# A change to a kernel

A Trainium2 kernel in Tile. Each change is traced through the code before it is run; then its result is given, and at the end why.

## The inputs

From the reference program:

~~~python
kernel_name = 'mk_gnn_preln_d1_gnn_r8_fca230'
_drawn_inputs = setup_inputs
def setup_inputs(seed: int=0):
    np.random.seed(seed)
    _w = jnp.asarray
    def _rec_inputs():
        import jax
        import jax.numpy as jnp
        _gk = jax.random.key(seed)
        x = -0.000202 + 1 * jax.random.normal(jax.random.fold_in(_gk, 1), (6250, 64), jnp.float32)
        _s = jax.random.randint(jax.random.fold_in(_gk, 2), (100000,), 0, 6250, jnp.int32)
        _d = jax.random.randint(jax.random.fold_in(_gk, 3), (100000,), 0, 6250, jnp.int32)
        _loop = jnp.arange(6250, dtype=jnp.int32)
        src = jnp.concatenate([_s, _d, _loop])
        dst = jnp.concatenate([_d, _s, _loop])
        _o = jnp.argsort(dst, stable=True)
        src = src[_o]
        dst = dst[_o]
        edge_attr_64 = -5.16925e-05 + 1.00005 * jax.random.normal(jax.random.fold_in(_gk, 11), (206250, 64), jnp.float32)
        return (x, src, dst, edge_attr_64)
    x, src, dst, edge_attr_64 = _rec_inputs()
    def _L0_gnn_setup():
        import jax, jax.numpy as jnp
        import numpy as np
        N_NODES = 12500
        N_EDGES = 200000
        D = 64
        key = jax.random.key(seed)
        ks = jax.random.split(key, 7)
        x = jax.random.normal(ks[0], (N_NODES, D), dtype=jnp.float32)
        edge_index = jax.random.randint(ks[1], (2, N_EDGES), 0, N_NODES, dtype=jnp.int64)
        edge_attr = jax.random.normal(ks[2], (N_EDGES, D), dtype=jnp.float32)
        s = 1.0 / np.sqrt(D)
        W1 = jax.random.normal(ks[3], (D, D), dtype=jnp.float32) * s
        b1 = jnp.zeros((D,), dtype=jnp.float32)
        W2 = jax.random.normal(ks[4], (D, D), dtype=jnp.float32) * s
        b2 = jnp.zeros((D,), dtype=jnp.float32)
        return {'x': x, 'edge_index': edge_index, 'edge_attr': edge_attr, 'W1': W1, 'b1': b1, 'W2': W2, 'b2': b2}
    _L0_gnn_all = _L0_gnn_setup()
    _L0_gnn_in = {k: v for k, v in _L0_gnn_all.items() if k in ('W1', 'b1', 'W2', 'b2')}
    del _L0_gnn_all
    return {'x': x, 'src': src, 'dst': dst, 'edge_attr_64': edge_attr_64, 'L0_gnn_W1': _L0_gnn_in['W1'], 'L0_gnn_b1': _L0_gnn_in['b1'], 'L0_gnn_W2': _L0_gnn_in['W2'], 'L0_gnn_b2': _L0_gnn_in['b2']}
def setup_inputs(seed=0):
    import zlib
    import numpy as np
    out = dict(_drawn_inputs(seed))
    spreads = {'L0_gnn_b1': (0.0, 0.8), 'L0_gnn_b2': (0.0, 0.8)}
    factors = {}
    for name, (base, spread) in spreads.items():
        noise = np.random.default_rng([zlib.crc32(name.encode()), seed]).standard_normal(out[name].shape)
        drawn = base * np.exp(spread * noise) if base else spread * noise
        out[name] = jnp.asarray(drawn.astype(out[name].dtype))
    for name, factor in factors.items():
        out[name] = (out[name] * factor).astype(out[name].dtype)
    return out
~~~

## The kernel

This version passes the check below.

~~~python
from contextlib import ExitStack
import concourse.bass as bass
import concourse.tile as tile
from concourse import mybir
from concourse.bass import ds
from concourse.masks import make_identity
from concourse._compat import with_exitstack
F32 = mybir.dt.float32
I32 = mybir.dt.int32
I16 = mybir.dt.int16
BF16 = mybir.dt.bfloat16
F16 = mybir.dt.float16
AF = mybir.ActivationFunctionType
ALU = mybir.AluOpType
AX = mybir.AxisListType
DVE = mybir.EngineType.DVE
N, E, D = 6250, 206250, 64
P = 128
G = 6
GE = P * G
NG = E // GE
TE = E - NG * GE
TP, TG = 71, 6
assert TP * TG == TE
TJ = 3
TD = TJ * P - (TE - P)
C = NG * G
CT = TJ + 1
CP = C + G
W = 32
WB = 512
R = 4
NB = N // (P * R)
TN = N - NB * P * R
EPS = 1e-5
LOOK = 12
AHEAD = 9
LAG = 2
AB = 4
RV = 16
H = 3
PP, RR = 112, 56
NP = PP * RR
assert (PP - 1) * RR < N <= NP
LASTR = N - (PP - 1) * RR
PARTS, BB = 28, 2
assert PARTS * BB == RR
S = 32
Q = PARTS * S // P
XC = 14
RAW = 5
F0 = RAW
KS = (NG + 1 - F0) // 2
assert F0 + 2 * KS == NG + 1
SETS = 3
assert KS % SETS == 0
NCH = KS // SETS
CC = SETS * 2 * H
ROUND = 1.5 * 2 ** 23
BIAS, STEP = 4096, 512
CHECKS = [NG // 4, NG // 2, 3 * NG // 4, NG - 6]
READY = [min(NG, -(-E * P * R * (c + 1) // (N * GE)) + 1) for c in range(NB)]
@with_exitstack
def kernel_body(
    ctx: ExitStack,
    tc: tile.TileContext,
    x: bass.AP,
    src_main: bass.AP,
    src_tail: bass.AP,
    dst_main: bass.AP,
    dst_tail: bass.AP,
    edge_attr: bass.AP,
    w1: bass.AP,
    b1: bass.AP,
    w2: bass.AP,
    b2: bass.AP,
    out: bass.AP,
):
    nc = tc.nc
    ctx.enter_context(tc.manual_schedule())
    const = ctx.enter_context(tc.tile_pool(name="const", bufs=1))
    edge = ctx.enter_context(tc.tile_pool(name="edge", bufs=LOOK))
    work = ctx.enter_context(tc.tile_pool(name="work", bufs=2))
    rank = ctx.enter_context(tc.tile_pool(name="rank", bufs=2))
    dram = ctx.enter_context(tc.tile_pool(name="dram", bufs=1, space=bass.MemoryType.DRAM))
    psum = ctx.enter_context(tc.tile_pool(name="psum", bufs=2, space=bass.MemoryType.PSUM))
    src_sb = const.tile([P, CP], I32, name="src_sb")
    dst_sb = const.tile([P, CP], I32, name="dst_sb")
    FIRST = (F0 + 2 * 2 * SETS) * G
    nc.sync.dma_start(out=src_sb[:, :FIRST], in_=src_main[:, :FIRST])
    ln_stack = ExitStack()
    lnp = ln_stack.enter_context(tc.tile_pool(name="ln", bufs=2))
    x_sb = lnp.tile([PP, RR, D], F32, name="x_sb", bufs=1)
    eps_sb = const.tile([P, 1], F32, name="eps_sb")
    nc.vector.memset(eps_sb, EPS)
    low = PP // 32 * 32
    nc.vector.memset(x_sb[low:PP, LASTR:].rearrange("p r d -> p (r d)"), 0.0)
    for r in range(0, RR, XC):
        nc.sync.dma_start(
            out=x_sb[:PP - 1, r:r + XC].rearrange("p r d -> p (r d)"),
            in_=x[:(PP - 1) * RR, :].rearrange("(p r) d -> p r d", r=RR)[:, r:r + XC].rearrange("p r d -> p (r d)"),
        )
        if r == 0:
            nc.sync.dma_start(out=x_sb[PP - 1:, :LASTR].rearrange("p r d -> p (r d)"),
                              in_=x[(PP - 1) * RR:, :].rearrange("(p r) d -> p (r d)", r=LASTR))
    nc.scalar.dma_start(out=src_sb[:, FIRST:C], in_=src_main[:, FIRST:])
    warm = const.tile([P, 1], F32, name="warm")
    nc.scalar.activation(warm, eps_sb, AF.Sqrt)
    def tail_load(t_sb, tail):
        flat = tail.rearrange("p j -> (p j)")
        nc.scalar.dma_start(out=t_sb[:, CP - CT:CP - 1], in_=flat[:TJ * P].rearrange("(p j) -> p j", j=TJ))
        nc.scalar.dma_start(out=t_sb[:, CP - 1:], in_=flat[TE - P:].rearrange("(p j) -> p j", j=1))
    nc.vector.memset(src_sb[:, C:CP - CT], 0.0)
    nc.vector.memset(dst_sb[:, C:CP - CT], 0.0)
    tail_load(src_sb, src_tail)
    nc.scalar.dma_start(out=dst_sb[:, :C], in_=dst_main)
    tail_load(dst_sb, dst_tail)
    w1_sb = const.tile([P, D], F32, name="w1_sb")
    w2_sb = const.tile([D, D], F32, name="w2_sb")
    b1_sb = const.tile([D, 1], F32, name="b1_sb")
    b2_sb = const.tile([P, D], F32, name="b2_sb")
    ident = lnp.tile([P, P], F32, name="ident", bufs=1)
    make_identity(nc, ident)
    slots = const.tile([P, WB], F32, name="slots")
    nc.gpsimd.iota(slots, pattern=[[1, WB]], base=1, channel_multiplier=0,
                   allow_small_or_imprecise_dtypes=True)
    ones = const.tile([P, P], F32, name="ones")
    nc.vector.memset(ones, 1.0)
    from0 = const.tile([P, S], F32, name="from0")
    nc.gpsimd.iota(from0, pattern=[[1, S]], base=0, channel_multiplier=0, allow_small_or_imprecise_dtypes=True)
    ident_b = const.tile([P, P], BF16, name="ident_b")
    nc.vector.tensor_copy(ident_b, ident)
    ones_b = const.tile([P, P], BF16, name="ones_b")
    nc.vector.memset(ones_b, 1.0)
    upper = const.tile([P, P], BF16, name="upper")
    nc.gpsimd.affine_select(out=upper, in_=ones_b, compare_op=ALU.is_gt, fill=0.0, base=0,
                            pattern=[[1, P]], channel_multiplier=-1)
    ids = const.tile([P, Q], F32, name="ids")
    for j in range(P // S):
        nc.gpsimd.iota(ids[j * S:(j + 1) * S], pattern=[[STEP * (P // S), Q]], base=BIAS + STEP * j,
                       channel_multiplier=1, allow_small_or_imprecise_dtypes=True)
    nodes_of = const.tile([P, BB], F32, name="nodes_of")
    nc.gpsimd.iota(nodes_of, pattern=[[PP, BB]], base=1, channel_multiplier=1, allow_small_or_imprecise_dtypes=True)
    hp = const.tile([PP, RR, 3, D], BF16, name="hp")
    h_rows = dram.tile([NP, D], F32, name="h_rows")
    z = const.tile([P, N + W], F32, name="z")
    nc.vector.memset(z[D:], 0.0)
    nc.vector.memset(z[:D, N:], 0.0)
    def attr_load(ea, g):
        if g < NG:
            nc.sync.dma_start(out=ea.rearrange("p j d -> p (j d)"),
                              in_=edge_attr[g * GE:(g + 1) * GE, :].rearrange("(p j) d -> p (j d)", j=G))
        else:
            nc.sync.dma_start(out=ea[:, G - CT:G - 1].rearrange("p j d -> p (j d)"),
                              in_=edge_attr[C * P:(C + TJ) * P, :].rearrange("(p j) d -> p (j d)", j=TJ))
            nc.sync.dma_start(out=ea[:, G - 1, :], in_=edge_attr[E - P:, :])
    def gather(xg, idx, n, rows):
        for j in range(n):
            nc.gpsimd.indirect_dma_start(
                out=xg[:, j, :], out_offset=None, in_=rows[:, :],
                in_offset=bass.IndirectOffsetOnAxis(ap=idx[:, j:j + 1], axis=0))
    def first_col(g):
        return 0 if g < NG else G - CT
    def pool_cols(g):
        return G - H if g >= F0 else G
    def load(g):
        ea = edge.tile([P, G, D], F32, name="ea")
        attr_load(ea, g)
        lo, hi = first_col(g), pool_cols(g)
        if g < RAW:
            xg = lnp.tile([P, G, D], F32, name="xr", bufs=RAW)
        else:
            xg = edge.tile([P, G - H, D], F32, name="xg")
        gather(xg[:, lo:], src_sb[:, g * G + lo:g * G + hi], hi - lo, x if g < RAW else h_rows)
        return ea, xg
    def cols_of(g):
        return slice(g * G + first_col(g), (g + 1) * G)
    loaded = [load(g) for g in range(RAW)]
    part = const.tile([P, NCH, CC], BF16, name="part")
    node = const.tile([P, NCH, CC], BF16, name="node")
    code = const.tile([P, NCH, CC], F32, name="code")
    of_part = const.tile([P, PARTS], F32, name="of_part")
    nc.vector.tensor_copy(of_part, from0[:, :PARTS])
    def of_sets(t_sb, c0, c1):
        g0, g1 = F0 + c0 * 2 * SETS, F0 + c1 * 2 * SETS
        return t_sb[:, g0 * G:g1 * G].rearrange("p (g j) -> p g j", j=G)[:, :, G - H:]
    def places(c0, c1):
        n = c1 - c0
        src = of_sets(src_sb, c0, c1)
        at = lambda t: t.rearrange("p c (g j) -> p (c g) j", j=H)
        row = lnp.tile([P, n, CC], F32, name="row", bufs=1)
        off = lnp.tile([P, n, CC], F32, name="off", bufs=1)
        second = lnp.tile([P, n, CC], F32, name="second", bufs=1)
        nc.vector.tensor_scalar(at(row), src, 1.0 / RR, 0.5 / RR - 0.5, op0=ALU.mult, op1=ALU.add)
        nc.vector.tensor_scalar(row, row, ROUND, ROUND - 1.0, op0=ALU.add, op1=ALU.subtract)
        nc.vector.scalar_tensor_tensor(at(off), at(row), float(-RR), src, op0=ALU.mult, op1=ALU.add)
        nc.vector.tensor_scalar(second, off, float(PARTS - RR), None, op0=ALU.is_ge)
        nc.vector.scalar_tensor_tensor(off, second, float(-PARTS), off, op0=ALU.mult, op1=ALU.add)
        nc.vector.scalar_tensor_tensor(node[:, c0:c1], second, float(PP), row, op0=ALU.mult, op1=ALU.add)
        nc.vector.tensor_scalar(part[:, c0:c1], off, float(RR), None, op0=ALU.add)
        nc.vector.tensor_scalar(code[:, c0:c1], off, float(STEP), float(BIAS + STEP * RR), op0=ALU.mult, op1=ALU.add)
    spot_rows = dram.tile([NCH * CC, P], BF16, name="spot_rows")
    ats, counts, marks, holds, ranks, spot_i = {}, {}, {}, {}, {}, {}
    def rank_at(c):
        ats[c] = rank.tile([P, CC, PARTS], BF16, name="at")
        nc.vector.tensor_tensor(ats[c], part[:, c].unsqueeze(2).to_broadcast([P, CC, PARTS]),
                                of_part.unsqueeze(1).to_broadcast([P, CC, PARTS]), ALU.is_equal)
    def rank_count(c):
        before = psum.tile([P, 2 * SETS, H, PARTS], F32, name="rows", bufs=2)
        at = ats[c].rearrange("p (g j) m -> p g j m", j=H)
        nc.tensor.matmul(before, upper, at, start=True, stop=False)
        for d in range(1, H):
            nc.tensor.matmul(before[:, :, d:], ones_b, at[:, :, :H - d], start=False, stop=(d == H - 1))
        counts[c] = before.rearrange("p g j m -> p (g j) m")
    def rank_of(c):
        mine = rank.tile([P, CC, PARTS], F16, name="mine", bufs=1)
        nc.vector.tensor_tensor(mine, counts.pop(c), ats[c], ALU.mult)
        ranks[c] = rank.tile([P, CC], F32, name="rank_of")
        nc.vector.tensor_reduce(ranks[c], mine, AX.X, ALU.add)
        spot_i[c] = rank.tile([P, CC], I16, name="spot_i")
        nc.vector.tensor_tensor(spot_i[c], ranks[c], code[:, c], ALU.add)
    def rank_marks(c):
        marks[c] = rank.tile([P, CC, PARTS], BF16, name="marks")
        nc.vector.tensor_tensor(marks[c], ats.pop(c), node[:, c].unsqueeze(2).to_broadcast([P, CC, PARTS]), ALU.mult)
    def rank_holds(c):
        holds[c] = rank.tile([P, CC, S], BF16, name="holds")
        nc.vector.tensor_tensor(holds[c], ranks[c].unsqueeze(2).to_broadcast([P, CC, S]),
                                from0.unsqueeze(1).to_broadcast([P, CC, S]), ALU.is_equal)
    def rank_fits(c):
        mine = of_sets(slot, c, c + 1)
        nc.vector.scalar_tensor_tensor(mine, ranks.pop(c).rearrange("p (g j) -> p g j", j=H), float(S), mine,
                                       op0=ALU.is_lt, op1=ALU.mult)
    def rank_turn(c):
        turned = psum.tile([CC, P], BF16, name="rows", bufs=2)
        nc.tensor.transpose(turned, spot_i.pop(c).bitcast(BF16), ident_b)
        sp = rank.tile([CC, P], BF16, name="sp")
        nc.scalar.copy(sp, turned)
        nc.sync.dma_start(out=spot_rows[c * CC:(c + 1) * CC, :], in_=sp)
    lines = {}
    def source(c):
        ps = psum.tile([PARTS, 2 * SETS, S], F32, name="rows", bufs=2)
        mk, oh = marks.pop(c), holds.pop(c)
        for i in range(2 * SETS):
            for t in range(H):
                nc.tensor.matmul(ps[:, i], mk[:, i * H + t, :], oh[:, i * H + t, :], start=(t == 0), stop=(t == H - 1))
        col = rank.tile([PARTS, 2 * SETS * S], I16, name="source")
        nc.scalar.copy(col, ps.rearrange("m i s -> m (i s)"))
        lines[c] = dram.tile([SETS, PARTS, 2 * S], I16, name="source_row", bufs=3)
        nc.sync.dma_start(out=lines[c].rearrange("k m s -> m k s"), in_=col.rearrange("m (k s) -> m k s", k=SETS))
    def ln_head(r):
        n = XC
        xv = x_sb[:, r:r + n]
        s = lnp.tile([PP, n], F32, name="ln_s")
        nc.vector.tensor_reduce(s, xv, AX.X, ALU.add)
        nc.vector.tensor_scalar_mul(s, s, 1.0 / D)
        nc.vector.tensor_tensor(xv, xv, s.unsqueeze(2).to_broadcast([PP, n, D]), ALU.subtract)
        sq = lnp.tile([PP, n, D], F32, name="ln_sq")
        nc.scalar.activation(sq, xv, AF.Square)
        return r, sq
    def ln_rows(r, sq):
        n = XC
        h = x_sb[:, r:r + n]
        v = lnp.tile([PP, n], F32, name="ln_v")
        nc.vector.tensor_reduce(v, sq, AX.X, ALU.add)
        nc.scalar.activation(v, v, AF.Sqrt, bias=eps_sb[:PP], scale=1.0 / D)
        nc.vector.reciprocal(v, v)
        nc.vector.scalar_tensor_tensor(h, h, 0.0, v.unsqueeze(2).to_broadcast([PP, n, D]),
                                       op0=ALU.max, op1=ALU.mult)
        nc.sync.dma_start(
            out=h_rows.rearrange("(p r) d -> p r d", r=RR)[:, r:r + n].rearrange("p r d -> p (r d)"),
            in_=h.rearrange("p r d -> p (r d)"),
        )
        return r, h
    def ln_turn(r, h):
        zv = z[:D, :NP].rearrange("d (p r) -> d p r", r=RR)
        for i in range(0, XC, 4):
            n = min(4, XC - i)
            pt = psum.tile([D, 4, PP], F32, name="rows", bufs=2)
            for u in range(n):
                nc.tensor.transpose(pt[:, u, :], h[:, i + u, :], ident[:PP, :PP])
            nc.scalar.copy(zv[:, :, r + i:r + i + n], pt[:, :n].rearrange("d u p -> d p u"))
    def ln_parts(r, h):
        hv = hp[:, r:r + XC]
        rest = lnp.tile([PP, XC, D], F32, name="rest")
        nc.scalar.copy(hv[:, :, 0], h)
        yield
        nc.vector.tensor_tensor(rest, h, hv[:, :, 0], ALU.subtract)
        nc.scalar.copy(hv[:, :, 1], rest)
        yield
        nc.vector.tensor_tensor(hv[:, :, 2], rest, hv[:, :, 1], ALU.subtract)
    def combine(xg, ea, n):
        nc.vector.tensor_tensor(xg[:, :n], xg[:, :n], ea[:, :n], ALU.add)
        msg = work.tile([P, G, D], F32, name="msg", bufs=3)
        nc.scalar.activation(msg[:, :n], xg[:, :n], AF.Relu)
        return msg
    left = const.tile([P, CP], I16, name="left")
    flag = const.tile([1, 1], I32, name="flag")
    most = const.tile([P, len(CHECKS)], F32, name="most")
    def find_left(i):
        lo = CHECKS[i - 1] * G if i else 0
        hi = CHECKS[i] * G if i + 1 < len(CHECKS) else CP
        lf, sl = left[:, lo:hi], slot[:, lo:hi]
        nc.vector.tensor_scalar(lf, sl, 1.0, None, op0=ALU.is_lt)
        nc.vector.scalar_tensor_tensor(lf, sl, float(W), lf, op0=ALU.is_gt, op1=ALU.add)
        nc.vector.scalar_tensor_tensor(lf, dst_sb[:, lo:hi], 1.0, lf, op0=ALU.add, op1=ALU.mult)
        if hi == CP:
            nc.vector.memset(left[:TD, CP - 1:], 0.0)
        nc.vector.tensor_reduce(most[:, i:i + 1], lf, AX.X, ALU.max)
        if hi < CP:
            return
        nc.vector.tensor_reduce(most[:, :1], most, AX.X, ALU.max)
        pf = psum.tile([P, R * D], F32, name="rows", bufs=2)
        nc.tensor.matmul(pf[0:1, 0:1], most[:, :1], ones[:, 0:1], start=True, stop=True)
        done = const.tile([1, NG + 1], F32, name="done")
        for c in range(-1, NB):
            to = READY[c + 1] + 1 if c + 1 < NB else NG + 1
            fr = READY[c] + 1 if c >= 0 else 0
            if fr < to:
                nc.vector.memset(done[:, fr:to], float(P * R * (c + 1)))
        nc.vector.tensor_tensor(done, base, done, ALU.is_lt)
        late = const.tile([1, 1], F32, name="late")
        nc.vector.tensor_reduce(late, done, AX.X, ALU.max)
        nc.vector.tensor_tensor(flag, late, pf[0:1, 0:1], ALU.add)
    starts = {}
    def window_start(g):
        if g % RV == 0:
            n = min(RV, NG + 1 - g)
            _, vals = nc.values_load_multi_w_load_instructions(
                dst_sb[0:1, g * G:(g + n - 1) * G + 1:G], engines=(DVE,), min_val=0, max_val=N - 1,
                skip_runtime_bounds_check_because="dst holds numbers of nodes")
            for k, v in enumerate(vals):
                starts[g + k] = v
        return starts.pop(g)
    backs, sources, spots, found, picked, halves, picks = {}, {}, {}, {}, {}, {}, {}
    def source_load(k):
        sources[k] = rank.tile([P, PARTS * 2 * S], I16, name="sources")
        nc.sync.dma_start(out=sources[k][:PP], in_=lines[k // SETS][k % SETS].rearrange("(o m) s -> o (m s)", o=1)
                          .to_broadcast([PP, PARTS * 2 * S]))
    def spot_load(k):
        spots[k] = rank.tile([P, 2 * H * P], BF16, name="spots")
        nc.sync.dma_start(out=spots[k], in_=spot_rows[k * 2 * H:(k + 1) * 2 * H, :]
                          .rearrange("(o t) s -> o (t s)", o=1).to_broadcast([P, 2 * H * P]))
    def find(k, b):
        if b == 0:
            found[k] = hot.tile([P, BB, PARTS, 2, S], BF16, name="found")
        nc.vector.tensor_scalar(found[k][:PP, b].rearrange("p m i s -> p (m i s)"), sources[k][:PP],
                                nodes_of[:PP, b:b + 1], None, op0=ALU.is_equal)
        if b == BB - 1:
            sources.pop(k)
    def back(k, q0, q1):
        if q0 == 0:
            backs[k] = hot.tile([P, Q, 2 * H, P], BF16, name="backs")
        for q in range(q0, q1):
            nc.vector.tensor_scalar(backs[k][:, q].rearrange("p t s -> p (t s)"), spots[k].bitcast(I16),
                                    ids[:, q:q + 1], None, op0=ALU.is_equal)
        if q1 == Q:
            spots.pop(k)
    J = P // S
    def slots_of(k, n0):
        ps = psum.tile([P, 2, 3 * D], F32, name="half", bufs=2)
        for u in range(2):
            i, q = divmod(n0 + u, Q)
            for b in range(BB):
                for j in range(J):
                    m = q * J + j
                    nc.tensor.matmul(ps[j * S:(j + 1) * S, u], found[k][:PP, b, m, i, :],
                                     hp[:, b * PARTS + m].rearrange("p t d -> p (t d)"),
                                     start=(b == 0), stop=(b == BB - 1))
        if n0 == 0:
            picked[k] = hot.tile([P, 2 * Q, 3 * D], BF16, name="picked")
        halves[k, n0] = ps
    def slots_out(k, n0):
        nc.scalar.copy(picked[k][:, n0:n0 + 2], halves.pop((k, n0)))
    def pick(g, cols):
        k, i = divmod(g - F0, 2)
        if cols[0] == 0:
            picks[g] = psum.tile([P, H, D], F32, name="pick", bufs=2)
        for u in cols:
            for q in range(Q):
                for t in range(3):
                    nc.tensor.matmul(picks[g][:, u], backs[k][:, q, i * H + u, :],
                                     picked[k][:, i * Q + q, t * D:(t + 1) * D],
                                     start=(q == 0 and t == 0), stop=(q == Q - 1 and t == 2))
    def norm_edges(xg):
        s = work.tile([P, G], F32, name="raw_s")
        nc.vector.tensor_reduce(s, xg, AX.X, ALU.add)
        nc.vector.tensor_scalar_mul(s, s, 1.0 / D)
        nc.vector.tensor_tensor(xg, xg, s.unsqueeze(2).to_broadcast([P, G, D]), ALU.subtract)
        sq = work.tile([P, G, D], F32, name="msg", bufs=3)
        nc.scalar.activation(sq, xg, AF.Square)
        fill()
        v = work.tile([P, G], F32, name="raw_v")
        nc.vector.tensor_reduce(v, sq, AX.X, ALU.add)
        nc.scalar.activation(v, v, AF.Sqrt, bias=eps_sb, scale=1.0 / D)
        fill()
        nc.vector.reciprocal(v, v)
        nc.vector.scalar_tensor_tensor(xg, xg, 0.0, v.unsqueeze(2).to_broadcast([P, G, D]),
                                       op0=ALU.max, op1=ALU.mult)
    aggs, hots, taken, msgs, banks = {}, {}, {}, {}, []
    def sum_into_z(g):
        at = window_start(g)
        nc.vector.tensor_tensor(z[:, ds(at, W)], z[:, ds(at, W)], aggs.pop(g), ALU.add)
    def one_hot(g):
        lo = first_col(g)
        n = G - lo
        oh = work.tile([P, G, W], F32, name="oh")
        nc.vector.tensor_tensor(
            oh[:, lo:], slot[:, cols_of(g)].unsqueeze(2).to_broadcast([P, n, W]),
            slots[:, :W].unsqueeze(1).to_broadcast([P, n, W]), ALU.is_equal)
        hots[g] = oh
    def enter(g):
        if g <= NG and g not in taken:
            taken[g] = loaded[g] if g < RAW else load(g)
    def messages(g):
        lo, m = first_col(g), pool_cols(g)
        ea, xg = taken.pop(g)
        if g < RAW:
            norm_edges(xg)
        nc.vector.tensor_tensor(ea[:, lo:m], ea[:, lo:m], xg[:, lo:m], ALU.add)
        if m < G:
            nc.vector.tensor_tensor(ea[:, m:], ea[:, m:], picks.pop(g), ALU.add)
        msg = work.tile([P, G, D], F32, name="msg", bufs=3)
        nc.scalar.activation(msg[:, lo:], ea[:, lo:], AF.Relu)
        msgs[g] = msg
    def window_sum(g):
        lo, oh, msg = first_col(g), hots.pop(g), msgs.pop(g)
        if g % AB == 0:
            banks.append(psum.tile([P, AB, W], F32, name="agg", bufs=2))
        pa = banks[-1][:, g % AB]
        for j in range(lo, G):
            i = (j - lo) % 2
            nc.tensor.matmul(pa[i * D:(i + 1) * D], msg[:, j, :], oh[:, j, :], start=(j < lo + 2), stop=(j >= G - 2))
        aggs[g] = pa
    xbs = {}
    def old_rows(c):
        n0 = c * P * R
        p, r = (P, R) if c < NB else (TN, 1)
        xb = work.tile([P, R, D], F32, name="xb")
        nc.sync.dma_start(out=xb[:p, :r].rearrange("p r d -> p (r d)"),
                          in_=x[n0:n0 + p * r, :].rearrange("(p r) d -> p (r d)", r=r))
        return xb
    def hidden(c):
        n0 = c * P * R
        p, r = (P, R) if c < NB else (TN, 1)
        p1 = psum.tile([D, P * R], F32, name="rows", bufs=2)
        nc.tensor.matmul(p1[:, :p * r], w1_sb, z[:, n0:n0 + p * r], start=True, stop=True)
        xb = xbs.pop(c) if c in xbs else old_rows(c)
        h1 = work.tile([D, R, P], F32, name="h1")
        nc.scalar.activation(h1[:, :r, :p], p1[:, :p * r].rearrange("d (p r) -> d r p", r=r), AF.Relu, bias=b1_sb)
        return h1, xb
    def result(c, h1, xb):
        n0 = c * P * R
        p, r = (P, R) if c < NB else (TN, 1)
        p2 = psum.tile([P, R * D], F32, name="rows", bufs=2)
        for k in range(r):
            nc.tensor.matmul(p2[:p, k * D:(k + 1) * D], h1[:, k, :p], w2_sb, start=True, stop=True)
        o = work.tile([P, R, D], F32, name="o")
        nc.scalar.copy(o[:p, :r].rearrange("p r d -> p (r d)"), p2[:p, :r * D])
        return o, xb
    def store(c, o, xb):
        n0 = c * P * R
        p, r = (P, R) if c < NB else (TN, 1)
        nc.vector.tensor_tensor(xb[:p, :r], xb[:p, :r], b2_sb[:p].unsqueeze(1).to_broadcast([p, r, D]), ALU.add)
        nc.vector.tensor_tensor(o[:p, :r], o[:p, :r], xb[:p, :r], ALU.add)
        nc.sync.dma_start(out=out[n0:n0 + p * r, :].rearrange("(p r) d -> p (r d)", r=r),
                          in_=o[:p, :r].rearrange("p r d -> p (r d)"))
    hid, res = {}, {}
    def blocks_behind(g):
        for c in sorted(res):
            store(c, *res.pop(c))
        for c in sorted(hid):
            res[c] = result(c, *hid.pop(c))
        for c in range(NB):
            if READY[c] == g:
                hid[c] = hidden(c)
    def chunk(i, then):
        if i % (2 * SETS) == 0 and 0 <= i // (2 * SETS) < NCH:
            then(i // (2 * SETS))
    def is_set(k):
        return 0 <= k < KS
    def half(g):
        k, i = divmod(g - F0, 2)
        first = ((0, 2), (8, 10))[i]
        later = ((4, 6), (12,))[i]
        now = is_set(k + 1)
        enter(g + AHEAD)
        if i == 0:
            if is_set(k + 3):
                source_load(k + 3)
        elif is_set(k + 3):
            spot_load(k + 3)
        if g >= 1:
            window_sum(g - 1)
        if now:
            for n0 in first:
                slots_of(k + 1, n0)
                slots_out(k + 1, n0)
        if g >= LAG:
            sum_into_z(g - LAG)
            blocks_behind(g - LAG)
        messages(g)
        if g < NG:
            pick(g + 1, (0, 1))
        if now:
            for n0 in later:
                slots_of(k + 1, n0)
                slots_out(k + 1, n0)
        if g < NG:
            pick(g + 1, (2,))
        one_hot(g)
        if i == 0:
            if is_set(k + 1):
                back(k + 1, 4, Q)
            if is_set(k + 2):
                find(k + 2, 0)
        else:
            if is_set(k + 2):
                back(k + 2, 0, 4)
                find(k + 2, 1)
        at = g - F0
        chunk(at + 14, rank_at)
        chunk(at + 13, rank_count)
        chunk(at + 12, rank_of)
        chunk(at + 11, rank_marks)
        chunk(at + 11, rank_turn)
        chunk(at + 10, rank_holds)
        chunk(at + 10, rank_fits)
        chunk(at + 9, source)
        if g in CHECKS:
            find_left(CHECKS.index(g))
    def fill():
        while split:
            if next(split[0], True) is None:
                return
            split.pop(0)
    slot = const.tile([P, CP], I16, name="slot")
    base = const.tile([1, NG + 1], F32, name="base")
    def slots_of_edges():
        nc.vector.tensor_copy(dst_sb[0:1, C:C + 1], dst_sb[0:1, CP - CT:CP - CT + 1])
        nc.vector.tensor_copy(base, dst_sb[0:1, 0:C + 1:G])
        pb = psum.tile([P, P * R], F32, name="rows", bufs=2)
        nc.tensor.matmul(pb[:, :NG + 1], ones[0:1, :], base, start=True, stop=True)
        nc.vector.scalar_tensor_tensor(
            slot[:, :C].rearrange("p (g j) -> p g j", j=G),
            dst_sb[:, :C].rearrange("p (g j) -> p g j", j=G), 1.0,
            pb[:, :NG].unsqueeze(2).to_broadcast([P, NG, G]), op0=ALU.add, op1=ALU.subtract)
        nc.vector.scalar_tensor_tensor(
            slot[:, CP - CT:], dst_sb[:, CP - CT:], 1.0,
            pb[:, NG:NG + 1].to_broadcast([P, CT]), op0=ALU.add, op1=ALU.subtract)
        nc.vector.memset(slot[:TD, CP - 1:], 0.0)
        nc.vector.memset(slot[:, C:CP - CT], 1.0)
    heads, rows = [], []
    places(0, 2)
    rank_at(0)
    rank_count(0)
    for r in range(0, RR, XC):
        heads.append(ln_head(r))
        if r == 0:
            rank_of(0)
            rank_marks(0)
            rank_holds(0)
        if len(heads) > 1:
            rows.append(ln_rows(*heads[-2]))
        if r == XC:
            rank_turn(0)
            source(0)
    rows.append(ln_rows(*heads[-1]))
    split = [ln_parts(*r) for r in rows]
    nc.sync.dma_start(out=w1_sb[:D], in_=w1)
    nc.sync.dma_start(out=w1_sb[D:], in_=w1)
    nc.sync.dma_start(out=w2_sb, in_=w2)
    nc.sync.dma_start(out=b1_sb, in_=b1.rearrange("(d o) -> d o", o=1))
    nc.sync.dma_start(out=b2_sb, in_=b2.rearrange("(o d) -> o d", o=1).to_broadcast([P, D]))
    slots_of_edges()
    for r in rows:
        ln_turn(*r)
    rank_fits(0)
    for g in range(AHEAD):
        enter(g)
    places(2, NCH)
    for k in (0, 1):
        source_load(k)
        spot_load(k)
    for g in range(RAW):
        enter(g + AHEAD)
        messages(g)
        one_hot(g)
        if g == 0:
            rank_at(1)
            rank_count(1)
        if g == 1:
            rank_of(1)
            rank_marks(1)
            rank_turn(1)
        if g == 2:
            rank_holds(1)
            rank_fits(1)
            source(1)
        if g == 3:
            rank_at(2)
            rank_count(2)
        if g >= 1:
            window_sum(g - 1)
        if g > LAG:
            sum_into_z(g - LAG - 1)
    sum_into_z(RAW - LAG - 1)
    while split:
        fill()
    ln_stack.close()
    hot = ctx.enter_context(tc.tile_pool(name="hot", bufs=2))
    find(0, 0)
    find(0, 1)
    back(0, 0, Q)
    for n0 in range(0, 2 * Q, 2):
        slots_of(0, n0)
        slots_out(0, n0)
    source_load(2)
    spot_load(2)
    pick(F0, (0, 1, 2))
    find(1, 0)
    find(1, 1)
    back(1, 0, 4)
    for g in range(F0, NG + 1):
        half(g)
    xbs[NB] = old_rows(NB)
    for c in sorted(hid):
        res[c] = result(c, *hid.pop(c))
    window_sum(NG)
    for c in sorted(res):
        store(c, *res.pop(c))
    for g in range(NG + 1 - LAG, NG + 1):
        sum_into_z(g)
    store(NB, *result(NB, *hidden(NB)))
    def all_windows(msg, lf, n):
        for w in range(0, N, WB):
            wn = min(WB, N - w)
            lw = work.tile([P, G], F32, name="lw")
            nc.vector.tensor_scalar(lw[:, :n], lf, float(w), None, op0=ALU.subtract)
            pw = psum.tile([D, WB], F32, name="rows", bufs=2)
            for j in range(n):
                ow = work.tile([P, WB], F32, name="ow")
                nc.vector.tensor_scalar(ow[:, :wn], slots[:, :wn], lw[:, j:j + 1], None, op0=ALU.is_equal)
                nc.tensor.matmul(pw[:, :wn], msg[:, j, :], ow[:, :wn], start=(j == 0), stop=(j == n - 1))
            nc.vector.tensor_tensor(z[:D, w:w + wn], z[:D, w:w + wn], pw[:, :wn], ALU.add)
    any_left = nc.values_load(flag[0:1, 0:1], min_val=0, max_val=P * N)
    with tc.If(any_left > 0):
        with tc.For_i(0, NG, 1) as i:
            idx = work.tile([P, G], I32, name="idx")
            lf = work.tile([P, G], F32, name="lf")
            nc.vector.tensor_copy(idx, src_sb[:, ds(i * G, G)])
            nc.vector.tensor_copy(lf, left[:, ds(i * G, G)])
            ea = edge.tile([P, G, D], F32, name="ea")
            nc.sync.dma_start(out=ea.rearrange("p j d -> p (j d)"),
                              in_=edge_attr[ds(i * GE, GE), :].rearrange("(p j) d -> p (j d)", j=G))
            xa = hot.tile([P, G, D], F32, name="xa")
            gather(xa, idx, G, h_rows)
            all_windows(combine(xa, ea, G), lf, G)
        ea = edge.tile([P, G, D], F32, name="ea")
        attr_load(ea, NG)
        xa = hot.tile([P, G, D], F32, name="xa")
        gather(xa[:, G - CT:], src_sb[:, CP - CT:], CT, h_rows)
        all_windows(combine(xa[:, G - CT:], ea[:, G - CT:], CT), left[:, CP - CT:], CT)
        for c in range(NB + 1):
            store(c, *result(c, *hidden(c)))
_OUTS = [((N, D), 'float32')]
def kernel(x, src, dst, edge_attr_64, L0_gnn_W1, L0_gnn_b1, L0_gnn_W2, L0_gnn_b2):
    import numpy as _np
    import concourse.bacc as _bacc
    import concourse.tile as _tile
    from concourse import mybir as _mybir
    from concourse.bass_utils import run_bass_kernel_spmd as _run
    def groups(a):
        a = _np.asarray(a)
        main = a[:NG * GE].reshape(NG, P, G).transpose(1, 0, 2).reshape(P, NG * G)
        return main, a[NG * GE:].reshape(TP, TG)
    src_main, src_tail = groups(src)
    dst_main, dst_tail = groups(dst)
    ins = {
        "x": x, "src_main": src_main, "src_tail": src_tail, "dst_main": dst_main, "dst_tail": dst_tail,
        "edge_attr": edge_attr_64, "w1": L0_gnn_W1, "b1": L0_gnn_b1, "w2": L0_gnn_W2, "b2": L0_gnn_b2,
    }
    nc = _bacc.Bacc("TRN2", target_bir_lowering=False, num_devices=1)
    arrays, args = {}, []
    for name, a in ins.items():
        a = _np.ascontiguousarray(a)
        arrays[f"in_{name}_dram"] = a
        args.append(nc.dram_tensor(f"in_{name}_dram", a.shape, _mybir.dt.from_np(a.dtype), kind="ExternalInput").ap())
    for i, (shape, dtype) in enumerate(_OUTS):
        dt = _mybir.dt.from_np(_np.dtype(dtype))
        args.append(nc.dram_tensor(f"out_{i}_dram", shape, dt, kind="ExternalOutput").ap())
    with _tile.TileContext(nc) as tc:
        kernel_body(tc, *args)
    r = _run(nc, [arrays], core_ids=[0])
    got = tuple(r.results[0][f"out_{i}_dram"] for i in range(len(_OUTS)))
    return got[0]
~~~

## The check

Each version is built for the chip and then run in the instruction-level simulator with its race detector on. The run must end, and the outputs must be finite and agree with the reference within bounds. A version can fail by a data race, a semaphore race, a deadlock, NaN or inf, wrong values, a read of memory that it has not written, or a refusal by the build. The simulator fills memory that was never written with NaN and refuses most reads of bytes that still belong to an earlier tile. Tile gives a tile its slot at its first write; tiles of one tag take their slots in the order in which the code first writes them, while other ready work may be reordered; a deadlock over slots is found when the kernel is built. The race detector takes semaphore waits and drains, with what follows from them, as order. Queue order serves between TensorE's matmuls and transposes, except in the row-tile case below; on another engine it does not order a compute instruction's write after an earlier compute instruction's read, whatever the distance. It also counts as data races, when nothing orders them, two engines on one PSUM bank and 32-partition quadrant, reads included; two matmuls from different row tiles of one tiling mode into one bank and quadrant; and two Pool instructions in which different Q7 cores both read or both write the same 16 partitions, the cores being counted from each operand's start partition. A wait on an engine's compute instruction covers its earlier compute instructions. Most reads of SBUF or PSUM bytes last written under another tensor's name are refused, padding included.

## Change 1, to the kernel above

~~~diff
--- before.py
+++ after.py
@@ -36,7 +36,7 @@
 LOOK = 12
 AHEAD = 9
 LAG = 2
-AB = 4
+AB = 8
 RV = 16
 H = 3
 PP, RR = 112, 56
@@ -373,14 +373,18 @@
         nc.scalar.copy(picked[k][:, n0:n0 + 2], halves.pop((k, n0)))
     def pick(g, cols):
         k, i = divmod(g - F0, 2)
-        if cols[0] == 0:
-            picks[g] = psum.tile([P, H, D], F32, name="pick", bufs=2)
+        ps, lo = picks[g][len(picks[g]) - 2 + (cols[0] > 0)]
         for u in cols:
             for q in range(Q):
-                for t in range(3):
-                    nc.tensor.matmul(picks[g][:, u], backs[k][:, q, i * H + u, :],
-                                     picked[k][:, i * Q + q, t * D:(t + 1) * D],
-                                     start=(q == 0 and t == 0), stop=(q == Q - 1 and t == 2))
+                nc.tensor.matmul(ps[:, u - lo, :3].rearrange("p t d -> p (t d)"), backs[k][:, q, i * H + u, :],
+                                 picked[k][:, i * Q + q], start=(q == 0), stop=(q == Q - 1))
+    def room(g):
+        ea, m = taken[g][0], G - H
+        picks[g] = []
+        for lo, n in ((0, 2), (2, 1)):
+            ps = psum.tile([P, 2, 4, D], F32, name="pick", bufs=3)
+            nc.scalar.copy(ps[:, :n, 3], ea[:, m + lo:m + lo + n])
+            picks[g].append((ps, lo))
     def norm_edges(xg):
         s = work.tile([P, G], F32, name="raw_s")
         nc.vector.tensor_reduce(s, xg, AX.X, ALU.add)
@@ -396,7 +400,8 @@
         nc.vector.reciprocal(v, v)
         nc.vector.scalar_tensor_tensor(xg, xg, 0.0, v.unsqueeze(2).to_broadcast([P, G, D]),
                                        op0=ALU.max, op1=ALU.mult)
-    aggs, hots, taken, msgs, banks = {}, {}, {}, {}, []
+    aggs, hots, taken, msgs = {}, {}, {}, {}
+    bank = psum.tile([P, AB, W], F32, name="agg", bufs=1)
     def sum_into_z(g):
         at = window_start(g)
         nc.vector.tensor_tensor(z[:, ds(at, W)], z[:, ds(at, W)], aggs.pop(g), ALU.add)
@@ -418,15 +423,14 @@
             norm_edges(xg)
         nc.vector.tensor_tensor(ea[:, lo:m], ea[:, lo:m], xg[:, lo:m], ALU.add)
         if m < G:
-            nc.vector.tensor_tensor(ea[:, m:], ea[:, m:], picks.pop(g), ALU.add)
+            for (ps, lo), n in zip(picks.pop(g), (2, 1)):
+                nc.vector.tensor_reduce(ea[:, m + lo:m + lo + n], ps[:, :n].rearrange("p j t d -> p j d t"), AX.X, ALU.add)
         msg = work.tile([P, G, D], F32, name="msg", bufs=3)
         nc.scalar.activation(msg[:, lo:], ea[:, lo:], AF.Relu)
         msgs[g] = msg
     def window_sum(g):
         lo, oh, msg = first_col(g), hots.pop(g), msgs.pop(g)
-        if g % AB == 0:
-            banks.append(psum.tile([P, AB, W], F32, name="agg", bufs=2))
-        pa = banks[-1][:, g % AB]
+        pa = bank[:, g % AB]
         for j in range(lo, G):
             i = (j - lo) % 2
             nc.tensor.matmul(pa[i * D:(i + 1) * D], msg[:, j, :], oh[:, j, :], start=(j < lo + 2), stop=(j >= G - 2))
@@ -500,6 +504,7 @@
             blocks_behind(g - LAG)
         messages(g)
         if g < NG:
+            room(g + 1)
             pick(g + 1, (0, 1))
         if now:
             for n0 in later:
@@ -616,7 +621,9 @@
         slots_out(0, n0)
     source_load(2)
     spot_load(2)
-    pick(F0, (0, 1, 2))
+    room(F0)
+    pick(F0, (0, 1))
+    pick(F0, (2,))
     find(1, 0)
     find(1, 1)
     back(1, 0, 4)
~~~

### Trace

1. The hunks, in diff order:
   - `AB` goes from 4 to 8, changing the shape and index of the "agg" tile.
   - `pick` writes `ps[:, u - lo, :3]`, 192 columns per matmul, taking its tile from a list. The new `room(g)` allocates two "pick" tiles `[P, 2, 4, D]` F32, bufs=3, and ScalarE copies part of `ea` into plane 3.
   - `banks` goes; one `bank` tile `[P, AB, W]`, tag "agg", bufs=1, appears.
   - `messages` replaces the add of `picks` by two `tensor_reduce` calls from PSUM into `ea`.
   - `window_sum` indexes `bank[:, g % AB]`.
   - `half` calls `room(g + 1)` before `pick(g + 1, (0, 1))`.
   - The prologue calls `room(F0)`, then `pick` twice.

2. PSUM space. "rows" has 2 buffers, the largest 512 fp32 (2048 B). "half" has 2, each 2·192 = 384 fp32 (1536 B, padded to a bank). "pick" has 3, each 2·4·64 = 512 fp32 = 2048 B, exactly a bank. "agg" has 1, 8·32 = 256 fp32 = 1024 B, padded to a bank. The sum is 2+2+3+1 = 8 banks, all there are. It fits.

3. `bank` with one buffer: can a later group overwrite a sum not yet read? NG = 206250 // 768 = 268.
   - First trips: in the RAW loop g=1 runs `window_sum(0)` into index 0; g=3 runs `window_sum(2)`, then `sum_into_z(0)`; g=4 runs `window_sum(3)`, then `sum_into_z(1)`. `sum_into_z(2)` follows the loop.
   - `half(5)` runs `window_sum(4)`, then `sum_into_z(3)`. A middle trip, `half(100)`, writes 99 at index 3 and reads 98 at index 2.
   - The end: `half(268)` writes 267 and reads 266; then `window_sum(268)` at index 4, then reads 267 and 268.
   At most three sums are outstanding, and index reuse comes after eight. No sum is lost.

4. Does a `start` matmul in `bank` spoil unread columns? `start=(j < lo + 2)` clears bits on the quadrants of `pa[i * D:(i + 1) * D]`. The Trainium skill's PSUM page says only bits are cleared, not data. Earlier groups are complete by then, each issued entirely within one `window_sum` call. Parity halves 0–63 and 64–127 lie in different quadrants, so the two open chains do not disturb each other. For g=268, lo=2: j=2,3 start and j=4,5 stop. Sums survive.

5. Is TensorE writing `bank` while VectorE reads another column of it? Now every group shares one bank. Both accesses name the same tile, and Tile orders any two engines on one bank within a tensor. `window_sum(g)` therefore waits for the preceding `sum_into_z`, which is earlier in program order. This costs overlap, not order.

6. `room(g)`: who wrote `ea`, and is `taken[g]` present? `room(F0)` needs `taken[5]`; `enter(g)` over range(9) has made it. In `half(g)`, g+1 ≤ 268 was entered earlier, and `messages(g + 1)` pops it only in the next half. For a normal group `attr_load` writes all six columns; for 268 it writes columns 2..4 and column 5. m = 3, so columns 3..5 that `room` reads are covered. Tile makes ScalarE wait for those DMAs.

7. `room` operands. `ps[:, :n, 3]` is `[P, n, 64]` F32 in PSUM; the source is `[P, n, 64]` F32 in SBUF. ScalarE may write 4-byte elements to PSUM. Legal.

8. Does `start=True` in `pick` erase plane 3? Index selection: the list has length 2, so `(0, 1)` selects entry 0 with lo=0, and `(2,)` selects entry 1 with lo=2, hence u−lo = 0, 1 and 0. Each chain runs q=0..6 (Q = 28·32/128 = 7), writing columns 0..191 or 256..447. Plane 3 is columns 192..255 and 448..511, which no matmul addresses. The start at u=1 clears bits in the whole bank, after the u=0 chain has ended. No matmul adds onto ScalarE's data, so the bit state of those columns is irrelevant; the same PSUM page says the cleared bytes keep their data. Plane 3 survives.

9. Matmul shapes. The output `[P, 3, 64]` flattens to 192 contiguous columns; the moving operand `picked[k][:, i * Q + q]` is `[128, 192]` BF16, the stationary `[128, 128]` BF16. It is the three old 64-column products side by side. All use 128 rows, so there is one row tile. The `picked` entries needed: for i=0, 0..6, filled by n0=0,2,4,6 in the previous set's first half; for i=1, 7..13, filled by n0=6..12 by the end of the previous set. All exist.

10. ScalarE writing plane 3 against TensorE writing planes 0..2 in one bank: could they collide? Columns are disjoint, so an address test alone would give no edge. Tile tracks at bank level within a tensor, so the matmul, issued later, waits on the copy. The reduce waits on the matmuls by a real overlap. This is the most delicate new access, and the bank-level order closes it.

11. "pick" slots, three for two tiles per group. `room(5)` takes slots 0, 1. `half(5)`: `messages(5)` reads both; `room(6)` takes slot 2, then slot 0 after the first reduce of 5. `half(6)`: `messages(6)` frees 2 and 0; `room(7)` takes 1, then 2. Each release comes from a reduce earlier in program order, and that reduce depends on earlier matmuls and copies. On ScalarE the copies follow `messages(g)`'s Relu, which needs only earlier work. Every edge points backwards, through group 268, so no cycle forms.

12. The reduce. Input `ps[:, :n]` viewed `[P, n, D, 4]`, reduced over X, gives `[P, n, D]`, the shape of `ea[:, m + lo:m + lo + n]`: n=2 covers columns 3, 4; n=1 covers column 5. One PSUM input, fp32 in and out, so no low-precision sum. For n=1 only j=0 is read, whose four planes are all written; j=1 is never touched. Value: three parts of h plus `ea`, which the old add computed, in another fp32 order.

13. Does the reduce overwrite `ea[:, m:]` before `room` has read it? The copy is earlier and through the same tile, so Tile places a wait on ScalarE. By then the matmul wait follows that copy too. The add on `ea[:, lo:m]` touches columns below m. Order holds.

14. The fallback under `tc.If` uses "rows", `edge` and `hot` tiles only; neither `bank` nor `picks` is used there. Nothing left stale.

15. Weighed: space is exact at eight banks, slots turn over without a cycle, and data outside the matmul columns is kept. The riskiest access is ScalarE's copy into plane 3 of a bank that TensorE then fills; it is closed by same-tile bank ordering and by `ps[:, u - lo, :3]` leaving plane 3 alone. The forecast is a pass.

Verdict before the run: it passes the check (chance of passing: 87 in 100).

### Result

The version read memory that it had not written, or went out of bounds.

~~~text
RuntimeError: Attempt to read data for sbuf tensor msg_1032 (id: 142) accessed memory that's potentially conflicting with
  - msg_705 (line 428, id: 121)
~~~

## Trying a fix

The message says that a read of tile `msg_1032` met bytes that still belong to the earlier `msg_705`, made on line 428, the `msg` line of `messages`. That function sets `lo` with `first_col(g)`, which is 0 below NG. Change 1's line `for (ps, lo), n in zip(picks.pop(g), (2, 1)):` rebinds the same local name, leaving `lo` at 2. The Relu then fills only `msg[:, 2:]`, while `window_sum` computes its own `lo`, 0, and reads columns 0 and 1. Groups below F0 skip the loop, so group 5 is likely the first hit; with three buffers its slot last held group 3's tile. NG escapes, its `lo` being 2 anyway. The repair must preserve the group's first column; renaming the loop variable does so. `pick` and `room` use `lo` only as the tile's column.

~~~diff
--- before.py
+++ after.py
@@ -424,6 +424,6 @@
         nc.vector.tensor_tensor(ea[:, lo:m], ea[:, lo:m], xg[:, lo:m], ALU.add)
         if m < G:
-            for (ps, lo), n in zip(picks.pop(g), (2, 1)):
-                nc.vector.tensor_reduce(ea[:, m + lo:m + lo + n], ps[:, :n].rearrange("p j t d -> p j d t"), AX.X, ALU.add)
+            for (ps, u), n in zip(picks.pop(g), (2, 1)):
+                nc.vector.tensor_reduce(ea[:, m + u:m + u + n], ps[:, :n].rearrange("p j t d -> p j d t"), AX.X, ALU.add)
         msg = work.tile([P, G, D], F32, name="msg", bufs=3)
         nc.scalar.activation(msg[:, lo:], ea[:, lo:], AF.Relu)
~~~

With `u` in the loop, `lo` stays 0 for groups 5 to 267 and 2 for 268, so the Relu writes every column that `window_sum` reads. The patch adds no tile or instruction, and PSUM stays at eight banks. What remains is a fault that the early stop hid: the later turns of the three "pick" slots, plane 3 beside the matmuls, or the single `bank`. Same-tile bank ordering should cover the last two, and the releases of step 11 the slots, so a pass is likely. Chance of passing: 88 in 100.

The patched version passed the check.

The pass confirms that the refused read came from the rebound `lo`, and it bears out the forecast: no hidden fault showed over the "pick" slots, plane 3 or the single `bank`. Which group failed first stays likely only. The patch cures the fault and gives up nothing of the change: the wide matmuls, `room` and the single bank stay. No other place needs mending. The patched version was not run on a chip.

## Why change 1 failed

A Python loop target is an ordinary local of its function, so it outlives the loop; that is Python's rule. Before the change, nothing between `first_col(g)` and the Relu bound that name, so the written columns matched those that `window_sum` reads. A chip would be harmed: by the code, stale values left by earlier "msg" tiles would be summed into `z` (not run). The refusal itself comes from the check.

The trace in hindsight. Step 12 took the reduce loop but stopped at its operands. It put in the loop's values, "n=2 covers columns 3, 4; n=1 covers column 5", and so used `lo` as 0 and 2, without asking where else that name lives. It said nothing of the lines after the loop, which the diff shows as context and of which the Relu line slices with that name.

Reading `messages` from top to bottom with one group's values would have settled it before the run, and so would setting the Relu's columns against `range(lo, G)` in `window_sum`.

Step 13's remark on `ea[:, lo:m]` holds: that add stands before the loop, where `lo` is still the first column. Step 3 followed the `bank` indices but not the "msg" columns that the matmuls read. Step 15's list of risks therefore left out the real one. The access it called riskiest, the copy into plane 3, is unchanged in the patched version, which passed. The deciding counts of steps 2, 3 and 11 hold. Step 14's word "only" is false: the fallback also takes `work` tiles, among them the "msg" tile of `combine`; its finding that neither `bank` nor `picks` is used there is right.

To carry over. When a change adds a Python loop or an assignment inside a function, check whether it rebinds a name that a later line of that function still uses with its old value. Where the name bounds a slice, compare the columns then written with those the consumer reads.
